# A change to a kernel

A Trainium2 kernel in raw Bass. Each change is traced through the code before it is run; then its result is given, and at the end why.

## The inputs

The reference program's inputs, by name, type and shape:

~~~text
r_bottom_output: float32 [2048, 128]
ids: int32 [2048, 26]
tbl_0: float32 [1250, 128]
tbl_1: float32 [12500, 128]
tbl_2: float32 [1250, 128]
tbl_3: float32 [12500, 128]
tbl_4: float32 [125000, 128]
tbl_5: float32 [1250, 128]
tbl_6: float32 [1000, 128]
tbl_7: float32 [1250, 128]
tbl_8: float32 [12500, 128]
tbl_9: float32 [1250, 128]
tbl_10: float32 [12500, 128]
tbl_11: float32 [12500, 128]
tbl_12: float32 [1250, 128]
tbl_13: float32 [12500, 128]
tbl_14: float32 [1000, 128]
tbl_15: float32 [12500, 128]
tbl_16: float32 [12500, 128]
tbl_17: float32 [1000, 128]
tbl_18: float32 [1250, 128]
tbl_19: float32 [1250, 128]
tbl_20: float32 [1000, 128]
tbl_21: float32 [1000, 128]
tbl_22: float32 [1250, 128]
tbl_23: float32 [1250, 128]
tbl_24: float32 [1250, 128]
tbl_25: float32 [1250, 128]
W_top1: float32 [479, 512]
b_top1: float32 [512]
W_top2: float32 [512, 256]
b_top2: float32 [256]
W_top3: float32 [256, 1]
~~~

## The kernel

This version passes the check below.

~~~python
import concourse.bass as bass
import numpy as np
from concourse import mybir
from contextlib import ExitStack
P = 128
BATCH = 2048
TILES = BATCH // P
D = 128
TABLES = 26
SLOTS = TABLES + 1
PAD = 32
NG = SLOTS - 1
HALF = SLOTS // 2
PAIRS = SLOTS * (SLOTS - 1) // 2
N1, N2 = 512, 256
C1 = N1 // P
PARTS = 2
GATHERED = 16
EXTRA = 2
HOT = TABLES - GATHERED
HOT_BASE = HOT - EXTRA
FOUR = 4
BLOCKS = P // PAD
TILE_COLUMNS = BLOCKS * GATHERED // FOUR
BOTTOM_SLOT = GATHERED + EXTRA
ROWS = 128
RING = 5
TURNED = 2
SHARING = 2
KEPT = 17
STAGES = 5
ONEHOTS = 6
BOTTOMS = 6
PIECE_MAX = 4
BITE = 2
RUNS = 2
THIRDS = [0, 21, 43, 64]
SPLIT_STEPS = 3
GROUPS_PER_BANK = 16
CHUNKS = [min(P, PAIRS - P * c) for c in range(-(-PAIRS // P))]
TAKEN = [8, 9, 9, 10, 9, 10, 9]
GROUPS = len(TAKEN)
STARTS = [sum(TAKEN[:n]) for n in range(GROUPS + 1)]
GROUP_OF = [n for n in range(GROUPS) for _ in range(TAKEN[n])]
WIDE = PAD * max(TAKEN)
UNITS = BLOCKS * TILES
LAST = UNITS - 2 * BLOCKS
THIRD = 2
HOTS = [HOT_BASE] + [HOT] * (GROUPS - 1)
FIRST = [sum(HOTS[:n]) for n in range(GROUPS + 1)]
ORDER = [list(range(HOTS[n])) if n < 2 else list(range(HOT))[::-1] for n in range(GROUPS)]
LOOKUPS = [(n, u) for n in range(GROUPS) for u in ORDER[n]]
LEAD = 4
SIDE = UNITS
STREAM = [0, 1, SIDE] + list(range(2, UNITS))
HEAD_TURNS = {1: 0, 2: 1, 4: SIDE, 6: 2, 7: 3}
TURN_FROM, TURN_TO = 10, UNITS - BLOCKS
BY_DMA = list(range(TURN_FROM, TURN_TO))
DIRECT = [n for n in STREAM if n not in BY_DMA]
NTH = {n: k for order in (DIRECT, BY_DMA) for k, n in enumerate(order)}
MOVED = {n: k + 1 for k, n in enumerate(STREAM)}
JOBS = [(2 * m, 2 * m + 1) for m in range(TILES // 2 - 1)] + [(TILES - 2,), (TILES - 1,)]
JOB_OF = {t: (g, tiles.index(t)) for g, tiles in enumerate(JOBS) for t in tiles}
def fold_rows(k):
    ends = [0] + [-(-(HALF + P * (c + 1)) // NG) for c in range(len(CHUNKS) - 1)] + [HALF + 1]
    return ends[k], ends[k + 1]
def hot_slot(u):
    return BOTTOM_SLOT + 1 + u if u < HOT_BASE else GATHERED + u - HOT_BASE
def pieces(chunks, most):
    return list(range(0, chunks, most)) + [chunks]
def kept(begin, end):
    out = []
    while begin < end:
        stop = min(end, (begin // KEPT + 1) * KEPT)
        out.append((begin, stop, slice(begin % KEPT, begin % KEPT + stop - begin)))
        begin = stop
    return out
def pick(rows):
    order = sorted(range(TABLES), key=lambda f: (rows[f], f))
    return order[:HOT], sorted(order[HOT:])
def features(hot, gathered):
    return [1 + f for f in gathered + hot[HOT_BASE:]] + [0] + [1 + f for f in hot[:HOT_BASE]]
def pair_row(a, b):
    f, g = min(a, b), max(a, b)
    return f * SLOTS - f * (f + 1) // 2 + g - f - 1
def folded_pairs():
    out = []
    for e in range(HALF, HALF + PAIRS):
        r, c = e // NG, e % NG
        if c >= HALF - r:
            out.append((HALF - r, c + 1))
        else:
            out.append((HALF + r, HALF + 1 + r + c))
    return out
def build(nc, table, rows_in, side_in, hot_ids, hot_tables, bottom_t, w1, b1, w2, row_vecs, out):
    fp32, fp32r, i16, i32 = mybir.dt.float32, mybir.dt.float32r, mybir.dt.int16, mybir.dt.int32
    ALU = mybir.AluOpType
    ACT = mybir.ActivationFunctionType
    HC = [t.shape[1] // D for t in hot_tables]
    HC_MAX = max(HC)
    PIECE = [pieces(c, PIECE_MAX) for c in HC]
    BITES = [pieces(c, BITE) for c in HC]
    FIRST_PIECE = [sum(len(p) - 1 for p in PIECE[:u]) for u in range(HOT + 1)]
    PIECE_OF = [(u, h) for u in range(HOT) for h in range(len(PIECE[u]) - 1)]
    ASKED = [(i, u, h) for i, (n, u) in enumerate(LOOKUPS) for h in range(len(BITES[u]) - 1)]
    FIRST_ASKED = [sum(1 for i, u, h in ASKED if LOOKUPS[i][0] < n) for n in range(GROUPS)]
    ASKED_AT = {(i, h): p for p, (i, u, h) in enumerate(ASKED)}
    LATE_PIECES = list(range(FIRST_PIECE[HOT_BASE], FIRST_PIECE[HOT]))
    PER_STEP = -(-len(LATE_PIECES) // SPLIT_STEPS)
    PRODUCTS = [[PARTS * sum(HC[u] for u in order[:k]) for k in range(len(order) + 1)] for order in ORDER]
    with ExitStack() as ctx:
        def sb(name, shape, dt=fp32):
            return ctx.enter_context(nc.sbuf_tensor(name, shape, dt))
        def ps(name, shape, dt=fp32):
            return ctx.enter_context(nc.psum_tensor(name, shape, dt))
        def sem(name):
            return ctx.enter_context(nc.semaphore(name))
        ident = sb("ident", [P, P])
        rows_sb = sb("rows_sb", [P, (TILES + 1) * TILE_COLUMNS], i32)
        side_sb = sb("side_sb", [P, 2 * FOUR], i32)
        idx = rows_sb[:, TILE_COLUMNS:(TILES + 1) * TILE_COLUMNS]
        X = sb("X", [P, RING, BLOCKS, D])
        planes = sb("planes", [P, TURNED, BLOCKS, 2, D], i16)
        turned = sb("turned", [P, TURNED, 2 * BLOCKS, P], i16)
        XT = sb("XT", [P, KEPT, PAD, SLOTS])
        ids_wide = sb("ids_wide", [ROWS, HOT, WIDE], i16)
        row_number = sb("row_number", [P, HC_MAX], i16)
        row_value = sb("row_value", [P, HC_MAX])
        minus_number = sb("minus_number", [P, HC_MAX], i16)
        minus_value = sb("minus_value", [P, HC_MAX])
        stage_sb = sb("stage_sb", [ROWS, STAGES * PIECE_MAX * D])
        stage = [stage_sb[:, PIECE_MAX * D * s:PIECE_MAX * D * (s + 1)] for s in range(STAGES)]
        tab = [sb(f"tab{u}", [ROWS, PARTS, HC[u] * D], fp32r) for u in range(HOT)]
        onehot = [sb(f"onehot{s}", [ROWS, BITE, WIDE], fp32r) for s in range(ONEHOTS)]
        bottomT = sb("bottomT", [P, BOTTOMS, P])
        Z = sb("Z", [P, NG, PAD])
        side = Z[:].rearrange("p g f -> p (g f)")[:, 0:FOUR * D].rearrange("p (k d) -> p k d", k=FOUR)
        folded = sb("folded", [P, HALF + 1, NG])
        fill_mask = sb("fill_mask", [P, HALF - 1, HALF - 1])
        w1_sb = sb("w1_sb", [P, len(CHUNKS) + 1, N1])
        w2_sb = sb("w2_sb", [P, C1, N2])
        b1_sb = sb("b1_sb", [P, C1])
        vec_sb = sb("vec_sb", [P, 2, N2])
        h1T = stage_sb[:, 0:C1 * 2 * P].rearrange("p (c s) -> p c s", c=C1)
        zt_at = [C1 * 2 * P + len(CHUNKS) * 2 * P * s for s in range(3)]
        ZT = [stage_sb[:, zt_at[s]:zt_at[s + 1]].rearrange("p (c t s) -> p c t s", t=2, s=P) for s in range(2)]
        h2 = sb("h2", [P, N2])
        y = sb("y", [P, TILES])
        distance = turned[:].rearrange("p s k r -> p (s k r)").bitcast(fp32)[:, 0:WIDE]
        xt_ps = ps("xt_ps", [P, 512])
        gram_ps = ps("gram_ps", [P, 2, 512])
        hot_ps = [ps(f"hot_ps{b}", [P, 512]) for b in range(2)]
        zt_ps = ps("zt_ps", [P, 512])
        h2_ps = ps("h2_ps", [P, 512])
        h1_ps = ps("h1_ps", [P, 512])
        rows_head_in = sem("rows_head_in")
        rows_loaded = sem("rows_loaded")
        side_loaded = sem("side_loaded")
        idx_head_ready = sem("idx_head_ready")
        idx_ready = sem("idx_ready")
        side_ready = sem("side_ready")
        side_gathered = sem("side_gathered")
        gathered = [sem(f"gathered{g}") for g in range(RING)]
        ids_first_in = sem("ids_first_in")
        ids_low_in = sem("ids_low_in")
        ids_high_in = sem("ids_high_in")
        stage_in = [sem(f"stage_in{s}") for s in range(STAGES)]
        bottom_in = [sem(f"bottom_in{s}") for s in range(BOTTOMS // 2)]
        w1_in = sem("w1_in")
        w2_in = sem("w2_in")
        b1_in = sem("b1_in")
        vecs_in = sem("vecs_in")
        ident_zero = sem("ident_zero")
        ident_ready = sem("ident_ready")
        mask_ones = sem("mask_ones")
        mask_ready = sem("mask_ready")
        rows_counted = sem("rows_counted")
        row_values = sem("row_values")
        minus_counted = sem("minus_counted")
        minus_values = sem("minus_values")
        distance_ready = sem("distance_ready")
        onehot_shared = sem("onehot_shared")
        pads_zero = sem("pads_zero")
        zt_pads_zero = sem("zt_pads_zero")
        part0 = sem("part0")
        part1 = sem("part1")
        onehot_ready = sem("onehot_ready")
        piece_used = sem("piece_used")
        hot_full = sem("hot_full")
        hot_placed = sem("hot_placed")
        bottom_placed = sem("bottom_placed")
        planes_ready = sem("planes_ready")
        xt_full = sem("xt_full")
        turned_in = [sem(f"turned_in{s}") for s in range(TURNED)]
        xt_moved = sem("xt_moved")
        gram_full = sem("gram_full")
        z_ready = sem("z_ready")
        last_copied = sem("last_copied")
        last_folded = sem("last_folded")
        last_turned = sem("last_turned")
        last_moved = sem("last_moved")
        folded_high = sem("folded_high")
        folded_all = sem("folded_all")
        zt_full = sem("zt_full")
        zt_moved = sem("zt_moved")
        h1_full = sem("h1_full")
        h1_moved = sem("h1_moved")
        h2_full = sem("h2_full")
        h2_moved = sem("h2_moved")
        prod_done = sem("prod_done")
        y_out = sem("y_out")
        block = ctx.enter_context(nc.Block())
        def wait(eng, s, value):
            if value > 0:
                eng.wait_ge(s, value)
        def hot_bank(i):
            if i < FIRST[THIRD]:
                return hot_ps[i % 2]
            return (hot_ps[0], hot_ps[1], xt_ps)[(i - FIRST[THIRD]) % 3]
        def width(n):
            return PAD * TAKEN[n]
        def last_bank(c):
            return (zt_ps, gram_ps[:, 0, :], gram_ps[:, 1, :])[c]
        def h2_half(t):
            return h2_ps[:, N2 * (t % 2):N2 * (t % 2 + 1)]
        def h1_bank(g, c):
            if g < len(JOBS) - 1:
                return h1_ps[:, 2 * P * (c % 2):2 * P * (c % 2) + P * len(JOBS[g])]
            return (h1_ps, hot_ps[0], hot_ps[1], xt_ps)[c][:, 0:P]
        def slice_of(b, begin=0, end=RUNS):
            n = GROUP_OF[b] + 1
            if n == GROUPS:
                return n, 0, 0
            at = RUNS * (b - STARTS[n - 1])
            slices = RUNS * TAKEN[n - 1]
            return n, PRODUCTS[n][-1] * (at + begin) // slices, PRODUCTS[n][-1] * (at + end) // slices
        def ended(b):
            n, low, high = slice_of(b)
            return [FIRST[n] + k for k in range(HOTS[n % GROUPS]) if low < PRODUCTS[n % GROUPS][k + 1] <= high]
        def placed_in(b):
            early = STARTS[GROUP_OF[b] + 2] - KEPT if GROUP_OF[b] + 2 <= GROUPS else 0
            if b < early:
                return []
            if b == early:
                return [i for k in range(STARTS[GROUP_OF[b]], b + 1) for i in ended(k)]
            return ended(b)
        def pieces_ended(b):
            n, low, high = slice_of(b)
            return [ASKED_AT[FIRST[n] + k, h] for k, u in enumerate(ORDER[n % GROUPS]) for h in range(len(BITES[u]) - 1)
                    if low < PRODUCTS[n % GROUPS][k] + PARTS * BITES[u][h + 1] <= high]
        def is_shared(p):
            i, u, h = ASKED[p]
            return LOOKUPS[i][0] < SHARING and h == 1 and i > 0
        def shared_until(p):
            return sum(1 for k in range(p) if is_shared(k))
        def is_last(p):
            i, u, h = ASKED[p]
            return h == len(BITES[u]) - 2
        def asked_of(q):
            u, k = PIECE_OF[q]
            return [ASKED_AT[u, h] for h in range(len(BITES[u]) - 1) if PIECE[u][k] <= BITES[u][h] < PIECE[u][k + 1]]
        def wait_bottom(eng, t):
            eng.wait_ge(bottom_in[t // 2 % 3], 16 * (t // BOTTOMS + 1))
        @block.sync
        def _(sp):
            LOW = HOT // 2
            def turn(n):
                k = NTH[n]
                if k == 0:
                    sp.wait_ge(onehot_shared, shared_until(len(ASKED)))
                sp.wait_ge(planes_ready, k + 1)
                if k >= TURNED:
                    sp.wait_ge(xt_moved, MOVED[BY_DMA[k - TURNED]])
                sp.dma_start_transpose(turned[:, k % TURNED, :, :], planes[:, k % TURNED, :, :, :].rearrange("p k h d -> p (k h d)")
                                       ).then_inc(turned_in[k % TURNED], 16)
            def load_low_ids(n):
                sp.wait_ge(onehot_ready, ASKED_AT[FIRST[n - 1] + LOW, 0])
                if n <= SHARING:
                    sp.wait_ge(onehot_shared, shared_until(ASKED_AT[FIRST[n - 1] + LOW, 0]))
                sp.dma_start(ids_wide[:, 0:LOW, 0:width(n)],
                             hot_ids[n:n + 1, 0:LOW, 0:width(n)].to_broadcast([ROWS, LOW, width(n)])
                             ).then_inc(ids_low_in, 16)
            def load_high_ids(n):
                wait(sp, onehot_ready, ASKED_AT[FIRST[n], 0])
                if 0 < n <= SHARING:
                    sp.wait_ge(onehot_shared, shared_until(ASKED_AT[FIRST[n], 0]))
                sp.dma_start(ids_wide[:, LOW:HOTS[n], 0:width(n)],
                             hot_ids[n:n + 1, LOW:HOTS[n], 0:width(n)].to_broadcast([ROWS, HOTS[n] - LOW, width(n)])
                             ).then_inc(ids_high_in, 16)
            def load_piece(q):
                u, h = PIECE_OF[q]
                begin, end = PIECE[u][h], PIECE[u][h + 1]
                wait(sp, part1, q - STAGES + 1)
                sp.dma_start(stage[q % STAGES][:, 0:D * (end - begin)], hot_tables[u][:, D * begin:D * end]
                             ).then_inc(stage_in[q % STAGES], 16)
            def load_bottom(k):
                slot = k % (BOTTOMS // 2)
                if k >= BOTTOMS // 2:
                    sp.wait_ge(h1_full, C1 * (k - BOTTOMS // 2 + 1))
                    sp.wait_ge(bottom_placed, 2 * (k - BOTTOMS // 2 + 1))
                sp.dma_start(bottomT[:, 2 * slot:2 * slot + 2, :], bottom_t[:, 2 * k:2 * k + 2, :]
                             ).then_inc(bottom_in[slot], 16)
            sp.dma_start(rows_sb[:, 0:2 * TILE_COLUMNS], rows_in[:, 0:2 * TILE_COLUMNS]).then_inc(rows_head_in, 16)
            sp.dma_start(side_sb[:], side_in).then_inc(side_loaded, 16)
            for q in range(STAGES):
                load_piece(q)
            sp.dma_start(rows_sb[:, 2 * TILE_COLUMNS:], rows_in[:, 2 * TILE_COLUMNS:]).then_inc(rows_loaded, 16)
            load_high_ids(0)
            for q in range(STAGES, FIRST_PIECE[HOT_BASE]):
                load_piece(q)
            sp.dma_start(b1_sb[:], b1).then_inc(b1_in, 16)
            load_bottom(0)
            load_low_ids(1)
            for q in LATE_PIECES[0:PER_STEP]:
                load_piece(q)
            load_high_ids(1)
            for q in LATE_PIECES[PER_STEP:]:
                load_piece(q)
            load_bottom(1)
            load_bottom(2)
            sp.dma_start(w1_sb[:], w1).then_inc(w1_in, 16)
            sp.dma_start(w2_sb[:], w2).then_inc(w2_in, 16)
            sp.dma_start(vec_sb[:], row_vecs.to_broadcast([P, 2, N2])).then_inc(vecs_in, 16)
            for b in range(LAST):
                n = GROUP_OF[b]
                if b == STARTS[n + 1] - 3 and n + 2 < GROUPS:
                    load_low_ids(n + 2)
                if b == STARTS[n] and 0 < n < GROUPS - 1:
                    load_high_ids(n + 1)
                if b + LEAD in BY_DMA:
                    turn(b + LEAD)
                k = b // (2 * BLOCKS) + 1
                if b % (2 * BLOCKS) == 3 and BOTTOMS // 2 <= k < TILES // 2:
                    load_bottom(k)
            sp.wait_ge(prod_done, TILES)
            sp.dma_start(out, y[:]).then_inc(y_out, 16)
            sp.wait_ge(y_out, 16)
        @block.gpsimd
        def _(pool):
            pool.memset(ident[:], 0.0).then_inc(ident_zero, 1)
            pool.wait_ge(ident_zero, 1)
            pool.affine_select(out=ident[:], in_=ident[:], compare_op=ALU.not_equal, fill=1.0, base=0,
                               pattern=[[-1, P]], channel_multiplier=1).then_inc(ident_ready, 1)
            pool.iota(row_number[:], pattern=[[ROWS, HC_MAX]], base=0, channel_multiplier=1
                      ).then_inc(rows_counted, 1)
            pool.iota(minus_number[:], pattern=[[-ROWS, HC_MAX]], base=0, channel_multiplier=-1
                      ).then_inc(minus_counted, 1)
            pool.memset(fill_mask[:], 1.0).then_inc(mask_ones, 1)
            pool.wait_ge(mask_ones, 1)
            pool.affine_select(out=fill_mask[:], in_=fill_mask[:], compare_op=ALU.is_ge, fill=0.0,
                               base=HALF - 2, pattern=[[-1, HALF - 1], [-1, HALF - 1]], channel_multiplier=0
                               ).then_inc(mask_ready, 1)
            pool.wait_ge(idx_head_ready, 1)
            for n in STREAM:
                if n == BLOCKS:
                    pool.wait_ge(idx_ready, 1)
                if n == SIDE:
                    pool.wait_ge(side_ready, 1)
                    for k in range(FOUR):
                        pool.indirect_dma_start(side[:, k, :], None, table,
                                                bass.IndirectOffsetOnAxis(side_sb[:, k:k + 1], 0)
                                                ).then_inc(side_gathered, 16)
                    continue
                before = n - RING
                if before >= 0 and before in BY_DMA:
                    pool.wait_ge(planes_ready, NTH[before] + 1)
                elif before >= 0:
                    pool.wait_ge(xt_full, NTH[before] + 1)
                for k in range(FOUR):
                    column = FOUR * n + k
                    pool.indirect_dma_start(X[:, n % RING, k, :], None, table,
                                            bass.IndirectOffsetOnAxis(idx[:, column:column + 1], 0)
                                            ).then_inc(gathered[n % RING], 16)
        @block.tensor
        def _(pe):
            def transposes(n):
                if n not in DIRECT:
                    return
                if n == SIDE:
                    pe.wait_ge(side_gathered, 16 * FOUR)
                else:
                    pe.wait_ge(gathered[n % RING], 16 * FOUR * (n // RING + 1))
                if NTH[n] > 0:
                    pe.wait_ge(xt_moved, MOVED[DIRECT[NTH[n] - 1]])
                for k in range(FOUR):
                    rows = side[:, k, :] if n == SIDE else X[:, n % RING, k, :]
                    mm = pe.transpose(xt_ps[:, P * k:P * (k + 1)], rows, ident[:])
                mm.then_inc(xt_full, 1)
            def gram_wait(b):
                t, j = b // BLOCKS, b % BLOCKS
                n = GROUP_OF[b]
                if b == 0:
                    pe.wait_ge(pads_zero, 1)
                pe.wait_ge(xt_moved, max(MOVED[b], MOVED[SIDE]))
                if b == STARTS[n]:
                    pe.wait_ge(hot_placed, FIRST[n + 1])
                if j == 0:
                    pe.wait_ge(bottom_placed, t + 1)
                    wait(pe, z_ready, t)
            def strips(b, begin, end):
                if begin == 0:
                    gram_wait(b)
                if begin < PAD < end:
                    gram_wait(b + 1)
                for k in range(begin, end):
                    at_block, pos = b + k // PAD, PAD * (b % BLOCKS) + k
                    group, q = pos // 4, pos % 4
                    at = NG * (group % GROUPS_PER_BANK)
                    sample = XT[:, at_block % KEPT, k % PAD, :]
                    mm = pe.matmul(gram_ps[PAD * q:PAD * q + SLOTS, group // GROUPS_PER_BANK, at:at + NG],
                                   sample, sample[:, 1:SLOTS], start=True, stop=True)
                if begin < PAD <= end or end == 2 * PAD:
                    mm.then_inc(gram_full, 2 if begin < PAD and end == 2 * PAD else 1)
            def lookups(n, begin, end):
                for at in range(begin, end):
                    k = sum(1 for p in PRODUCTS[n][1:] if p <= at)
                    i, u = FIRST[n] + k, ORDER[n][k]
                    c, part = (at - PRODUCTS[n][k]) // PARTS, (at - PRODUCTS[n][k]) % PARTS
                    if at == PRODUCTS[n][k]:
                        wait(pe, hot_placed, i - (1 if i < FIRST[THIRD] + 2 else 2))
                    h = sum(1 for begin in BITES[u][1:] if begin <= c)
                    p = ASKED_AT[i, h]
                    if part == 0 and c == BITES[u][h]:
                        if n <= 1 and c in PIECE[u]:
                            pe.wait_ge(part0, FIRST_PIECE[u] + PIECE[u].index(c) + 1)
                            pe.wait_ge(part1, FIRST_PIECE[u] + PIECE[u].index(c) + 1)
                        pe.wait_ge(onehot_ready, p + 1)
                        if is_shared(p):
                            pe.wait_ge(onehot_shared, shared_until(p + 1))
                    mm = pe.matmul(hot_bank(i)[:, 0:width(n)], tab[u][:, part, D * c:D * (c + 1)],
                                   onehot[p % ONEHOTS][:, c - BITES[u][h], 0:width(n)],
                                   start=(c == 0 and part == 0), stop=(c == HC[u] - 1 and part == PARTS - 1))
                    if at + 1 == PRODUCTS[n][k + 1]:
                        mm.then_inc(hot_full, 1)
                    elif part == PARTS - 1 and c + 1 == BITES[u][h + 1]:
                        mm.then_inc(piece_used, 1)
            def z_transposes(t):
                if t == 0:
                    pe.wait_ge(zt_pads_zero, 1)
                pe.wait_ge(folded_all, t + 1)
                wait(pe, zt_moved, t)
                pairs = folded[:].rearrange("p r c -> p (r c)")[:, HALF:HALF + PAIRS]
                for c, k in enumerate(CHUNKS):
                    mm = pe.transpose(zt_ps[0:k, P * c:P * (c + 1)], pairs[:, P * c:P * c + k], ident[:])
                mm.then_inc(zt_full, 1)
            def layer1(g, c):
                tiles = JOBS[g]
                count = len(tiles)
                if c == 0:
                    if g == 0:
                        pe.wait_ge(w1_in, 16)
                    pe.wait_ge(zt_moved, tiles[-1] + 1)
                    wait_bottom(pe, tiles[0])
                if c % 2 == 0:
                    wait(pe, h1_moved, C1 * g + c)
                bottom = tiles[0] % BOTTOMS
                pe.matmul(h1_bank(g, c), w1_sb[:, len(CHUNKS), P * c:P * (c + 1)],
                          bottomT[:, bottom:bottom + count, :], start=True, stop=False)
                for j, k in enumerate(CHUNKS):
                    mm = pe.matmul(h1_bank(g, c), w1_sb[0:k, j, P * c:P * (c + 1)],
                                   ZT[g % 2][0:k, j, 0:count, :], start=False, stop=(j == len(CHUNKS) - 1))
                mm.then_inc(h1_full, 1)
            def bottoms_last(begin, end):
                g = len(JOBS) - 1
                wait_bottom(pe, TILES - 1)
                pe.wait_ge(h1_moved, C1 * g)
                pe.wait_ge(hot_placed, len(LOOKUPS))
                if end == C1:
                    pe.wait_ge(xt_moved, len(STREAM))
                for c in range(begin, end):
                    pe.matmul(h1_bank(g, c), w1_sb[:, len(CHUNKS), P * c:P * (c + 1)],
                              bottomT[:, (TILES - 1) % BOTTOMS, :], start=True, stop=False)
            def z_transpose_last(c):
                k = CHUNKS[c]
                pe.wait_ge(last_folded, c + 1)
                if c == 0:
                    pe.wait_ge(zt_moved, TILES - 1)
                pairs = folded[:].rearrange("p r c -> p (r c)")[:, HALF:HALF + PAIRS]
                pe.transpose(last_bank(c)[0:k, 0:P], pairs[:, P * c:P * c + k], ident[:]).then_inc(last_turned, 1)
            def layer1_last(c, j):
                g = len(JOBS) - 1
                k = CHUNKS[j]
                if c == 0:
                    pe.wait_ge(last_moved, j + 1)
                mm = pe.matmul(h1_bank(g, c), w1_sb[0:k, j, P * c:P * (c + 1)], ZT[g % 2][0:k, j, 0, :],
                               start=False, stop=(j == len(CHUNKS) - 1))
                if j == len(CHUNKS) - 1:
                    mm.then_inc(h1_full, 1)
            def layer2(t, begin=0, end=C1):
                g = JOB_OF[t][0]
                if t == 0:
                    pe.wait_ge(w2_in, 16)
                if begin == 0 and (t % 2 == 0 or t >= TILES - 2):
                    wait(pe, h2_moved, t)
                for c in range(begin, end):
                    pe.wait_ge(h1_moved, C1 * g + c + 1)
                    mm = pe.matmul(h2_half(t), h1T[:, c, P * (t % 2):P * (t % 2 + 1)], w2_sb[:, c, :],
                                   start=(c == 0), stop=(c == C1 - 1))
                if end == C1 and t >= TILES - 2:
                    mm.then_inc(h2_full, 1)
                elif end == C1 and t % 2 == 1:
                    mm.then_inc(h2_full, 2)
            def pair(b):
                t, j = b // BLOCKS, b % BLOCKS
                g = t // 2 - 1
                layers = g >= 0 and (t % 2 == 1 or j > 0)
                early = b + LEAD < TURN_FROM
                lookups(*slice_of(b))
                strips(b, THIRDS[0], THIRDS[1])
                if layers and t % 2 == 0:
                    layer1(g, 0)
                    layer1(g, 1)
                elif layers and j == 0:
                    layer1(g, 2)
                    layer1(g, 3)
                elif layers:
                    layer2(2 * g)
                    layer2(2 * g + 1)
                else:
                    lookups(*slice_of(b + 1, 0, 1))
                if early:
                    transposes(b + LEAD)
                strips(b, THIRDS[1], THIRDS[2])
                lookups(*slice_of(b + 1, 0 if layers else 1, RUNS))
                strips(b, THIRDS[2], THIRDS[3])
                if j == 0 and t > 0:
                    z_transposes(t - 1)
                if early:
                    transposes(b + 1 + LEAD)
            def last_blocks():
                b, t = LAST, TILES - 2
                pe.wait_ge(hot_placed, 1 + max(i for i in range(len(LOOKUPS)) if hot_bank(i) is xt_ps))
                strips(b, THIRDS[0], THIRDS[1])
                transposes(b + 4)
                strips(b, THIRDS[1], THIRDS[2])
                z_transposes(t - 1)
                strips(b, THIRDS[2], THIRDS[3])
                layer1(len(JOBS) - 3, 0)
                layer1(len(JOBS) - 3, 1)
                b += 2
                strips(b, THIRDS[0], THIRDS[1])
                transposes(b + 3)
                strips(b, THIRDS[1], THIRDS[2])
                layer1(len(JOBS) - 3, 2)
                layer1(len(JOBS) - 3, 3)
                strips(b, THIRDS[2], THIRDS[3])
                transposes(b + 4)
                layer2(t - 2)
                layer2(t - 1)
                b, t = LAST + BLOCKS, TILES - 1
                strips(b, THIRDS[0], THIRDS[1])
                z_transposes(t - 1)
                strips(b, THIRDS[1], THIRDS[2])
                layer1(len(JOBS) - 2, 0)
                layer1(len(JOBS) - 2, 1)
                strips(b, THIRDS[2], THIRDS[3])
                transposes(b + 3)
                layer1(len(JOBS) - 2, 2)
                strips(b + 2, 0, PAD)
                layer1(len(JOBS) - 2, 3)
                bottoms_last(0, C1 - 1)
                strips(b + 3, 0, PAD)
                layer2(t - 1, 0, C1 - 1)
                z_transpose_last(0)
                layer2(t - 1, C1 - 1, C1)
                z_transpose_last(1)
                bottoms_last(C1 - 1, C1)
                for c in range(C1):
                    layer1_last(c, 0)
                z_transpose_last(2)
                for c in range(C1):
                    for j in range(1, len(CHUNKS)):
                        layer1_last(c, j)
                layer2(t)
            pe.wait_ge(ident_ready, 1)
            for u in range(HOT_BASE):
                lookups(0, PRODUCTS[0][u], PRODUCTS[0][u + 1])
                if u in HEAD_TURNS:
                    transposes(HEAD_TURNS[u])
            for b in range(0, LAST, 2):
                pair(b)
            last_blocks()
        def move_direct(eng, copy, b):
            eng.wait_ge(xt_full, NTH[b] + 1)
            if b == SIDE:
                copy(XT[:, 0:2 * BLOCKS, :, GATHERED:GATHERED + EXTRA],
                     xt_ps[:].rearrange("d (k b s) -> d b s k", k=EXTRA, s=PAD)).then_inc(xt_moved, 1)
                return
            wait(eng, gram_full, b - KEPT + 1)
            copy(XT[:, b % KEPT, :, 0:GATHERED].rearrange("d s (k f) -> d s k f", f=FOUR),
                 xt_ps[:].rearrange("d (k s f) -> d s k f", s=PAD, f=FOUR)).then_inc(xt_moved, 1)
        def move_turned(eng, copy, b):
            slot = NTH[b] % TURNED
            words = XT[:].bitcast(i16).rearrange("d b s (f h) -> d b s f h", h=2)
            eng.wait_ge(turned_in[slot], 16 * (NTH[b] // TURNED + 1))
            wait(eng, gram_full, b - KEPT + 1)
            for h in range(2):
                moved = copy(words[:, b % KEPT, :, 0:GATHERED, h].rearrange("d s (k f) -> d s k f", f=FOUR),
                             turned[:, slot, h::2, :].rearrange("d k (s f) -> d s k f", f=FOUR))
            moved.then_inc(xt_moved, 1)
        @block.vector
        def _(dve):
            def one_hot(p):
                if p >= len(ASKED):
                    return
                i, u, h = ASKED[p]
                n = LOOKUPS[i][0]
                if p == 0:
                    dve.wait_ge(ids_first_in, 16)
                k = i - FIRST[n]
                if h == 0 and k == (1 if n == 0 else 0):
                    dve.wait_ge(ids_low_in, 16 * (n + 1))
                if k == HOT // 2 and h == 0:
                    dve.wait_ge(ids_high_in, 16 * (n + 1))
                before = p - ONEHOTS
                if before >= 0 and is_last(before):
                    dve.wait_ge(hot_full, ASKED[before][0] + 1)
                elif before >= 0:
                    dve.wait_ge(piece_used, sum(1 for k in range(before + 1) if not is_last(k)))
                for c in range(BITES[u][h], BITES[u][h + 1] - (1 if is_shared(p) else 0)):
                    compared = dve.tensor_scalar(onehot[p % ONEHOTS][:, c - BITES[u][h], 0:width(n)],
                                                 ids_wide[:, k, 0:width(n)], row_value[:, c:c + 1], None, ALU.is_equal)
                compared.then_inc(onehot_ready, 1)
            def z_transpose(t):
                dve.wait_ge(gram_full, BLOCKS * (t + 1))
                wait(dve, folded_all, t)
                dve.transpose(Z[:].rearrange("p g (b m) -> p g b m", b=2),
                              gram_ps[:, :, 0:NG * GROUPS_PER_BANK].rearrange("p b (m g) -> p g b m", g=NG)
                              ).then_inc(z_ready, 1)
            def fold(t):
                dve.wait_ge(z_ready, t + 1)
                wait(dve, zt_full, t)
                dve.tensor_copy(folded[:], Z[:, :, HALF::-1].rearrange("p g f -> p f g")).then_inc(folded_high, 1)
                dve.wait_ge(folded_high, t + 1)
                first = PAD * (HALF - 1) + HALF + 1 + PAD + 1
                low = Z[:].rearrange("p g f -> p (g f)")[:, first:first + (PAD + 1) * (HALF - 1)]
                dve.copy_predicated(folded[:, 1:HALF, 0:HALF - 1], fill_mask[:].bitcast(i32),
                                    low.rearrange("p (r c) -> p r c", c=PAD + 1)[:, :, 0:HALF - 1]
                                    ).then_inc(folded_all, 1)
            def fold_last(k):
                begin, end = fold_rows(k)
                if k == 0:
                    dve.wait_ge(z_ready, TILES)
                    dve.wait_ge(zt_full, TILES - 1)
                dve.tensor_copy(folded[:, begin:end, :],
                                Z[:, :, HALF::-1].rearrange("p g f -> p f g")[:, begin:end, :]).then_inc(last_copied, 1)
                dve.wait_ge(last_copied, k + 1)
                first = PAD * (HALF - 1) + HALF + 1 + PAD + 1
                low = Z[:].rearrange("p g f -> p (g f)")[:, first:first + (PAD + 1) * (HALF - 1)]
                low = low.rearrange("p (r c) -> p r c", c=PAD + 1)
                r, e = max(begin, 1), min(end, HALF)
                dve.copy_predicated(folded[:, r:e, 0:HALF - 1], fill_mask[:, r - 1:e - 1, :].bitcast(i32),
                                    low[:, r - 1:e - 1, 0:HALF - 1]).then_inc(last_folded, 1)
            def move_zt(t):
                g, at = JOB_OF[t]
                dve.wait_ge(zt_full, t + 1)
                if t == 0:
                    dve.wait_ge(part1, FIRST_PIECE[HOT])
                wait(dve, h1_full, C1 * (g - 1))
                dve.tensor_copy(ZT[g % 2][:, :, at, :],
                                zt_ps[:, 0:len(CHUNKS) * P].rearrange("p (c s) -> p c s", s=P)).then_inc(zt_moved, 1)
            def layer3(t):
                if t == 0:
                    dve.wait_ge(vecs_in, 16)
                dve.wait_ge(h2_full, t + 1 if t >= TILES - 2 else t + 2 - t % 2)
                wait(dve, prod_done, t)
                dve.tensor_tensor(h2[:], h2_half(t), vec_sb[:, 0, :], ALU.add).then_inc(h2_moved, 1)
                dve.wait_ge(h2_moved, t + 1)
                dve.scalar_tensor_tensor(h2[:], h2[:], 0.0, vec_sb[:, 1, :], ALU.max, ALU.mult,
                                         accum_out=y[:, t:t + 1]).then_inc(prod_done, 1)
            def split_second(q):
                u, h = PIECE_OF[q]
                at = slice(D * PIECE[u][h], D * PIECE[u][h + 1])
                dve.wait_ge(part0, q + 1)
                dve.tensor_tensor(tab[u][:, 1, at], stage[q % STAGES][:, 0:at.stop - at.start], tab[u][:, 0, at],
                                  ALU.subtract).then_inc(part1, 1)
            def step(b):
                t, j = b // BLOCKS, b % BLOCKS
                if j == 0 and t > 0:
                    z_transpose(t - 1)
                if j == 2 and 0 < t < TILES - 2:
                    move_zt(t - 1)
                freed = pieces_ended(b)
                for p in freed[:1]:
                    one_hot(p + ONEHOTS)
                if 3 <= t < TILES - 2 and t % 2 == 1 and j == 3:
                    layer3(t - 3)
                for p in freed[1:]:
                    one_hot(p + ONEHOTS)
                if j == 0 and t > 0:
                    fold(t - 1)
                for q in LATE_PIECES[PER_STEP * b:PER_STEP * (b + 1)]:
                    split_second(q)
                if t >= 4 and t % 2 == 0 and j == 0:
                    if t == TILES - 2:
                        move_zt(t - 1)
                    layer3(t - 3)
                if t == TILES - 1 and j == 0:
                    move_zt(t - 1)
                    layer3(t - 3)
                    layer3(t - 2)
            chunks = idx.rearrange("p (t c) -> p t c", t=TILES)
            starts = rows_sb[:, 0:TILE_COLUMNS].rearrange("p (t c) -> p t c", t=1)
            dve.wait_ge(rows_head_in, 16)
            dve.tensor_tensor(chunks[:, 0:1, :], chunks[:, 0:1, :], starts, ALU.add).then_inc(idx_head_ready, 1)
            dve.wait_ge(rows_counted, 1)
            dve.tensor_copy(row_value[:], row_number[:]).then_inc(row_values, 1)
            dve.wait_ge(minus_counted, 1)
            dve.tensor_copy(minus_value[:], minus_number[:]).then_inc(minus_values, 1)
            dve.wait_ge(row_values, 1)
            for q in range(FIRST_PIECE[HOT_BASE]):
                if q == FIRST_PIECE[1]:
                    dve.wait_ge(side_loaded, 16)
                    dve.tensor_tensor(side_sb[:, 0:FOUR], side_sb[:, 0:FOUR], side_sb[:, FOUR:2 * FOUR], ALU.add
                                      ).then_inc(side_ready, 1)
                    dve.wait_ge(rows_loaded, 16)
                    dve.tensor_tensor(chunks[:, 1:, :], chunks[:, 1:, :],
                                      starts.to_broadcast([P, TILES - 1, TILE_COLUMNS]), ALU.add).then_inc(idx_ready, 1)
                for p in asked_of(q):
                    one_hot(p)
                split_second(q)
            dve.memset(gram_ps[:], 0.0).then_inc(pads_zero, 1)
            dve.wait_ge(mask_ready, 1)
            for p in range(FIRST_ASKED[1], FIRST_ASKED[1] + ONEHOTS):
                one_hot(p)
            for b in range(TILES * BLOCKS):
                step(b)
            z_transpose(TILES - 1)
            for k in range(len(CHUNKS)):
                fold_last(k)
            layer3(TILES - 2)
            layer3(TILES - 1)
        @block.scalar
        def _(act):
            def move(n):
                if n in DIRECT:
                    move_direct(act, nc.scalar.copy, n)
                else:
                    move_turned(act, nc.scalar.copy, n)
            def split_words(n):
                if n not in BY_DMA:
                    return
                k = NTH[n]
                act.wait_ge(gathered[n % RING], 16 * FOUR * (n // RING + 1))
                if k >= TURNED:
                    act.wait_ge(turned_in[k % TURNED], 16 * (k // TURNED))
                act.copy(planes[:, k % TURNED, :, :, :],
                         X[:, n % RING, :, :].bitcast(i16).rearrange("p k (d h) -> p k h d", h=2)
                         ).then_inc(planes_ready, 1)
            def place_hot(i):
                n, u = LOOKUPS[i]
                act.wait_ge(hot_full, i + 1)
                wait(act, gram_full, STARTS[n + 1] - KEPT)
                for begin, end, at in kept(STARTS[n], STARTS[n + 1]):
                    columns = slice(PAD * (begin - STARTS[n]), PAD * (end - STARTS[n]))
                    placed = act.copy(XT[:, at, :, hot_slot(u)],
                                      hot_bank(i)[:, columns].rearrange("d (b s) -> d b s", s=PAD))
                placed.then_inc(hot_placed, 1)
            def place_bottom(t):
                if t == TILES:
                    return
                wait(act, gram_full, BLOCKS * (t + 1) - KEPT)
                wait_bottom(act, t)
                bottoms = bottomT[:, t % BOTTOMS, :].rearrange("d (q g) -> d g q", q=4)
                for begin, end, at in kept(BLOCKS * t, BLOCKS * (t + 1)):
                    rows = slice(PAD // 4 * (begin - BLOCKS * t), PAD // 4 * (end - BLOCKS * t))
                    placed = act.copy(XT[:, at, :, BOTTOM_SLOT].rearrange("d b (g q) -> d (b g) q", q=4), bottoms[:, rows, :])
                placed.then_inc(bottom_placed, 1)
            def relu(g, c):
                tiles = JOBS[g]
                act.wait_ge(h1_full, C1 * g + (c + 1 if g == len(JOBS) - 1 else c - c % 2 + 2))
                if c == 0:
                    wait(act, h2_full, tiles[0] if len(tiles) == 2 else tiles[0] - 1)
                if g == 0 and c == 0:
                    act.wait_ge(part1, FIRST_PIECE[HOT])
                at = P * (tiles[0] % 2)
                act.activation(h1T[:, c, at:at + P * len(tiles)], h1_bank(g, c), ACT.Relu,
                               bias=b1_sb[:, c:c + 1]).then_inc(h1_moved, 1)
            def split_first(q):
                u, h = PIECE_OF[q]
                at = slice(D * PIECE[u][h], D * PIECE[u][h + 1])
                act.wait_ge(stage_in[q % STAGES], 16 * (q // STAGES + 1))
                act.copy(tab[u][:, 0, at], stage[q % STAGES][:, 0:at.stop - at.start]).then_inc(part0, 1)
            def relus(t, j):
                g = t // 2 - 1
                if g < 0 or t >= TILES - 2:
                    return
                if t % 2 == 0 and j == 3:
                    relu(g, 0)
                    relu(g, 1)
                if t % 2 == 1 and j == 1:
                    relu(g, 2)
                    relu(g, 3)
            def step(b):
                t, j = b // BLOCKS, b % BLOCKS
                relus(t, j)
                placed = placed_in(b)
                for i in placed[:1]:
                    if i not in ended(b):
                        place_hot(i)
                split_words(b + LEAD)
                for i in placed[1:]:
                    if i not in ended(b):
                        place_hot(i)
                for p in pieces_ended(b):
                    if is_last(p) and ASKED[p][0] in placed:
                        place_hot(ASKED[p][0])
                    one_hot_share(p + ONEHOTS)
                if j == 2:
                    place_bottom(t + 1)
                for q in LATE_PIECES[PER_STEP * b:PER_STEP * (b + 1)]:
                    split_first(q)
                if b + LEAD < TURN_FROM:
                    move(b + LEAD)
                if b + LEAD - 1 in BY_DMA:
                    move(b + LEAD - 1)
            def last_blocks():
                b = LAST
                for n in range(b + LEAD - 1, TURN_TO):
                    move(n)
                place_bottom(TILES - 1)
                move(b + 4)
                relu(len(JOBS) - 3, 0)
                relu(len(JOBS) - 3, 1)
                move(b + 5)
                relu(len(JOBS) - 3, 2)
                relu(len(JOBS) - 3, 3)
                move(b + 6)
                relu(len(JOBS) - 2, 0)
                relu(len(JOBS) - 2, 1)
                move(b + 7)
                relu(len(JOBS) - 2, 2)
                relu(len(JOBS) - 2, 3)
                for k in range(len(CHUNKS)):
                    act.wait_ge(last_turned, k + 1)
                    act.copy(ZT[(len(JOBS) - 1) % 2][0:CHUNKS[k], k, 0, :], last_bank(k)[0:CHUNKS[k], 0:P]
                             ).then_inc(last_moved, 1)
                for c in range(C1):
                    relu(len(JOBS) - 1, c)
            LOW = HOT // 2
            act.dma_start(ids_wide[:, 0:1, 0:width(0)], hot_ids[0:1, 0:1, 0:width(0)].to_broadcast([ROWS, 1, width(0)])
                          ).then_inc(ids_first_in, 16)
            act.dma_start(ids_wide[:, 1:LOW, 0:width(0)],
                          hot_ids[0:1, 1:LOW, 0:width(0)].to_broadcast([ROWS, LOW - 1, width(0)])
                          ).then_inc(ids_low_in, 16)
            act.memzero(zt_ps[:]).then_inc(zt_pads_zero, 1)
            def one_hot_share(p):
                if p >= len(ASKED) or not is_shared(p):
                    return
                i, u, h = ASKED[p]
                n, c = LOOKUPS[i][0], BITES[u][h + 1] - 1
                if n == 0 and u == 1:
                    act.wait_ge(minus_values, 1)
                if u == (1 if n == 0 else 0):
                    act.wait_ge(ids_low_in, 16 * (n + 1))
                if u == HOT // 2:
                    act.wait_ge(ids_high_in, 16 * (n + 1))
                before = p - ONEHOTS
                if before >= 0 and is_last(before):
                    act.wait_ge(hot_full, ASKED[before][0] + 1)
                elif before >= 0:
                    act.wait_ge(piece_used, sum(1 for k in range(before + 1) if not is_last(k)))
                wait(act, onehot_shared, shared_until(p))
                act.activation(distance[:, 0:width(n)], ids_wide[:, u, 0:width(n)], ACT.Abs, bias=minus_value[:, c:c + 1]
                               ).then_inc(distance_ready, 1)
                act.wait_ge(distance_ready, shared_until(p) + 1)
                act.activation(onehot[p % ONEHOTS][:, c - BITES[u][h], 0:width(n)], distance[:, 0:width(n)], ACT.Relu,
                               bias=1.0, scale=-1.0).then_inc(onehot_shared, 1)
            for u in range(HOT_BASE):
                for q in range(FIRST_PIECE[u], FIRST_PIECE[u + 1]):
                    split_first(q)
                    for p in asked_of(q):
                        one_hot_share(p)
                if u > 0:
                    place_hot(u - 1)
                if u - 1 in HEAD_TURNS:
                    move(HEAD_TURNS[u - 1])
            for p in range(FIRST_ASKED[1], FIRST_ASKED[1] + ONEHOTS - 1):
                one_hot_share(p)
            place_hot(HOT_BASE - 1)
            if HOT_BASE - 1 in HEAD_TURNS:
                move(HEAD_TURNS[HOT_BASE - 1])
            one_hot_share(FIRST_ASKED[1] + ONEHOTS - 1)
            act.wait_ge(b1_in, 16)
            place_bottom(0)
            for b in range(LAST):
                step(b)
            last_blocks()
def kernel(**inputs):
    import numpy as _np
    import concourse.bacc as _bacc
    from concourse import mybir as _mybir
    from concourse.bass_utils import run_bass_kernel_spmd as _run
    tables = [_np.asarray(inputs[f"tbl_{f}"]) for f in range(TABLES)]
    hot, rest = pick([t.shape[0] for t in tables])
    ids = _np.asarray(inputs["ids"])
    pos = _np.arange(P)
    lane = PAD * (pos % 4) + pos // 4
    sample = lane[None, :] * TILES + _np.arange(TILES)[:, None]
    listed = rest + hot[HOT_BASE:]
    begins = _np.cumsum([0] + [tables[f].shape[0] for f in listed])[:-1].astype(_np.int32)
    wanted = ids[sample][:, :, rest].reshape(TILES, BLOCKS, PAD, GATHERED // FOUR, FOUR)
    columns = wanted.transpose(2, 4, 0, 1, 3).reshape(P, TILES * TILE_COLUMNS)
    starts = _np.tile(begins[:GATHERED].reshape(GATHERED // FOUR, FOUR).T, (PAD, BLOCKS))
    side = ids[sample][0:2, :, hot[HOT_BASE:]].transpose(1, 2, 0).reshape(P, FOUR)
    side_starts = _np.tile(_np.repeat(begins[GATHERED:], 2), (P, 1))
    hot_ids = _np.zeros((GROUPS, HOT, WIDE), _np.int16)
    blocks = ids[sample][:, :, hot].reshape(TILES * BLOCKS, PAD, HOT)
    for n in range(GROUPS):
        hot_ids[n, :HOTS[n], :PAD * TAKEN[n]] = blocks[STARTS[n]:STARTS[n + 1]].reshape(-1, HOT).T[ORDER[n]]
    feature = features(hot, rest)
    pairs = [pair_row(feature[a], feature[b]) for a, b in folded_pairs()]
    order = pairs + [0] * (P * len(CHUNKS) - PAIRS) + [PAIRS + d for d in range(D)]
    w1 = _np.asarray(inputs["W_top1"])[order].reshape(len(CHUNKS) + 1, P, N1).transpose(1, 0, 2)
    host = {
        "table": _np.concatenate([tables[f] for f in listed], axis=0),
        "rows": _np.concatenate([starts, columns], axis=1),
        "side": _np.concatenate([side, side_starts], axis=1).astype(_np.int32),
        "hot_ids": hot_ids,
        "bottom_t": _np.asarray(inputs["r_bottom_output"]).reshape(P, TILES, D).transpose(2, 1, 0),
        "w1": w1,
        "b1": _np.asarray(inputs["b_top1"]).reshape(C1, P).T,
        "w2": _np.asarray(inputs["W_top2"]).reshape(C1, P, N2).transpose(1, 0, 2),
        "vecs": _np.stack([_np.asarray(inputs["b_top2"]), _np.asarray(inputs["W_top3"])[:, 0]])[None],
    }
    for u, f in enumerate(hot):
        padded = _np.pad(tables[f], ((0, -tables[f].shape[0] % ROWS), (0, 0)))
        host[f"hot{u}"] = padded.reshape(-1, ROWS, D).transpose(1, 0, 2).reshape(ROWS, -1)
    nc = _bacc.Bacc("TRN2", target_bir_lowering=False, num_devices=1, dynamic_dma_scratch_size=2048)
    arrays, dram = {}, {}
    for name, a in host.items():
        a = _np.ascontiguousarray(a)
        arrays[f"in_{name}_dram"] = a
        dram[name] = nc.dram_tensor(f"in_{name}_dram", a.shape, _mybir.dt.from_np(a.dtype), kind="ExternalInput").ap()
    out = nc.dram_tensor("out_0_dram", (P, TILES), _mybir.dt.float32, kind="ExternalOutput").ap()
    build(nc, dram["table"], dram["rows"], dram["side"], dram["hot_ids"], [dram[f"hot{u}"] for u in range(HOT)],
          dram["bottom_t"], dram["w1"], dram["b1"], dram["w2"], dram["vecs"], out)
    r = _run(nc, [arrays], core_ids=[0])
    return _np.asarray(r.results[0]["out_0_dram"]).reshape(BATCH, 1)
~~~

## The check

Each version is built for the chip and then run in the instruction-level simulator with its race detector on. The run must end, and the outputs must be finite and agree with the reference within bounds. A version can fail by a data race, a semaphore race, a deadlock, NaN or inf, wrong values, a read of memory that it has not written, or a refusal by the build. The simulator fills memory that was never written with NaN and refuses most reads of bytes that still belong to an earlier tile.

## Change 1, to the kernel above

~~~diff
--- before.py
+++ after.py
@@ -506,7 +506,7 @@
                 layers = g >= 0 and (t % 2 == 1 or j > 0)
                 early = b + LEAD < TURN_FROM
                 lookups(*slice_of(b))
-                strips(b, THIRDS[0], THIRDS[1])
+                strips(b, 0, PAD)
                 if layers and t % 2 == 0:
                     layer1(g, 0)
                     layer1(g, 1)
@@ -516,13 +516,10 @@
                 elif layers:
                     layer2(2 * g)
                     layer2(2 * g + 1)
-                else:
-                    lookups(*slice_of(b + 1, 0, 1))
                 if early:
                     transposes(b + LEAD)
-                strips(b, THIRDS[1], THIRDS[2])
-                lookups(*slice_of(b + 1, 0 if layers else 1, RUNS))
-                strips(b, THIRDS[2], THIRDS[3])
+                lookups(*slice_of(b + 1))
+                strips(b, PAD, 2 * PAD)
                 if j == 0 and t > 0:
                     z_transposes(t - 1)
                 if early:
~~~

### Trace

1. The diff, all inside `pair(b)`:
   - Hunk 1: `strips(b, THIRDS[0], THIRDS[1])`, i.e. (0, 21), becomes `strips(b, 0, PAD)`, i.e. (0, 32). It touches reads of XT, writes of `gram_ps`, and the place of the `gram_full` increment.
   - Hunk 2a: the `else` branch with `lookups(*slice_of(b + 1, 0, 1))` goes. It touches `hot_ps`, `xt_ps`, `onehot` and `tab`.
   - Hunk 2b: strips (21, 43), a part of the lookups and strips (43, 64) become the whole `lookups(*slice_of(b + 1))`, then `strips(b, PAD, 2 * PAD)`, i.e. (32, 64).

2. Coverage of lookups. `slice_of(b + 1)` has defaults 0..RUNS, so all products of block b+1 run once. Before, layers pairs ran 0..2 in one go and the others ran 0..1 and 1..2. The order of products is the same, so `hot_full` and `piece_used` count alike.

3. `gram_full` counts. For (0, 32), `begin < PAD <= end` is 0 < 32 <= 32, so the increment is 1. For (32, 64), `end == 2 * PAD` holds and `begin < PAD` does not, so it is 1 again. That makes two per pair, as before. The first comes earlier than the old strip 43 and covers exactly block b. The counts close.

4. Could the new order deadlock? Strips 21..31 need only what `gram_wait(b)` already asked. In pairs 0, 2 and 4 `transposes(b + 4)` now precedes the first half of lookups(b+1). It waits for the move of b+3, made in ACT `step(b - 1)`, whose own waits reach only products of slice b-1 and earlier. Lookups of b+1 need placements from earlier slices, whose `gram_full` demands are met no later than before. No cycle appears.

5. Which `gram_wait` calls remain? `strips` calls `gram_wait(b)` if `begin == 0` and `gram_wait(b + 1)` if `begin < PAD < end`. Old (21, 43): 21 < 32 < 43 is true. New (0, 32): 32 < 32 is false. New (32, 64): 32 < 32 is false. So `gram_wait(b + 1)` is never called for any odd block up to 55. The lost waits are `xt_moved >= MOVED[b+1]`, and `hot_placed >= FIRST[n+1]` where b+1 is a group start. The `j == 0` waits do not apply to odd blocks.

6. Do other waits stand in at the head? Pair 0: `transposes(4)` waits for the move of 3, which covers block 1, and `gram_wait(0)` waits for group 0's placements. Pair 2: `transposes(6)` covers block 3. Pair 4: `transposes(8)` covers block 5, and its later `transposes(9)` waits for the move of 8, which covers block 7. Pair 8: `hot_placed >= 18` is met by ACT in step 7, after the move of 9 in step 5. These first trips close.

7. Middle trip: STARTS is 0, 8, 17, 26, 36, 45, 55, 64. The odd starts are 17, 45 and 55. FIRST is 0, 8, 18, 28, and so on, so block 17 needs lookups 18..27 placed: `hot_placed >= 28`. Lookup 27 ends in slice 16, and ACT places it in `step(16)`: `act.copy(XT[:, at, :, hot_slot(u)], ...)` for blocks 17..25, the first at ring slot 0.

8. What does PE wait for in pair 16 before reading `XT[:, 17 % 17, ...]`? `gram_wait(16)` is in group 1 and asks no new `hot_placed`; `bottom_placed >= 5` comes from step 14. `lookups` of slice 17 starts at i = 28 and waits `hot_placed >= 26`. Reaching 28 needs i = 30 to start within the first ninth of ten lookups taken largest first, so it does not. `layers` is false at t = 4, j = 0. `z_transposes(3)` comes after the strips. DVE's one-hot waits hang on `hot_full` and `piece_used`, which say nothing of ACT's copy.

9. So the strips of block 17 read XT slot 0 while ACT's copy of lookup 27 writes it, with no ordering. The Trainium skill's overview says engines run in parallel and synchronize only through semaphores. The same hole stands at 45 and 55. The move of odd blocks from 11 on in step b-2 is covered only incidentally by hot-bank waits, which a long lookup spanning blocks can fail to give.

10. Last trip: pair 54 holds block 55, same gap. `last_blocks` keeps (21, 43), and its single strips use begin 0, so it is intact.

11. Weighing: there is no cycle and no count error. The slots read hold older finite data from block 0, so NaN is unlikely. Wrong values may also follow from timing, but the missing order exists on every schedule and the race detector should meet it first. Forecast: a data race on XT between PE strips and ACT placement or move.

Verdict before the run: it fails with a data race (chance of passing: 3 in 100).

### Result

The version failed with a data race.

~~~text
RaceCondition: Single-core race (core 0)
READ(XT) without proper synchronization with prior op WRITE(XT) which is Activation instruction #139, but this READ is only synchronized with Activation instructions through #135.
Prior Instruction I-7006 : ACT TensorCopy wait:S[gram_full]>=9 out=[dt.float32@XT_set+20:[[14688, 128], [27, 288]]] in=[dt.float32@xt_ps_set:[[512, 128], [1, 288]]]  update:S[hot_placed]++1
Current Instruction I-2624 :  PE Matmult out=[dt.float32@gram_ps_set+208:[[1024, 27], [1, 26]]] in=[dt.float32@XT_set+1:[[14688, 128], [1, 26]], dt.float32@XT_set:[[14688, 128], [1, 27]]] start_tensor_calc=True stop_tensor_calc=True tile_size=(128, 32) tile_position=(0, 0) 
~~~

## Trying a fix

Steps 5 to 9 found this. Gram column 208 is 8 * 26, block 17's first strip in pair 16. `XT_set+20` from `xt_ps`, waiting `gram_full` 9 = 26 - 17, is lookup 26. `strips` must call `gram_wait(b + 1)` when begin equals PAD, for every pair.

~~~diff
--- before.py
+++ after.py
@@ -401,5 +401,5 @@
                 if begin == 0:
                     gram_wait(b)
-                if begin < PAD < end:
+                if begin <= PAD < end:
                     gram_wait(b + 1)
                 for k in range(begin, end):
~~~

The (32, 64) call now waits for the odd block's move and, at blocks 17, 45 and 55, for its group's placements. Calls (21, 43) keep their wait, and (0, 32) adds none. The added risk is a deadlock, but the needed copies belong to slices already issued, and `gram_full` for block b is raised before `lookups` of b+1. Counts stay equal. An order that the old interleaving gave by chance is the remaining, small risk. Chance of passing: 93 in 100.

The patched version passed the check.

The run confirms that the wait restored in `strips` cures the fault without undoing the new order; the patched version was not run on a chip. It adds no wait beyond the one lost, and since the test sits in the helper it mends every pair together, 45 and 55 included, though no run tested those alone. "`strips` must call" is too strong: any wait for the same counts ahead of these reads would serve.

## Why change 1 failed

The rule is in the Trainium skill's overview page: engines run in parallel and order each other only by semaphores. Before the change, the range (21, 43) contained `PAD` strictly inside it, so `begin < PAD < end` held and TensorE waited for the odd block's move and its group's placements before strip 32. The new ranges (0, 32) and (32, 64) only touch `PAD`, so that wait went, and nothing ordered ACT's copy of lookup 26 before the strips of block 17. A chip could multiply stale slots (not run).

The trace in hindsight. The forecast was right, by the real cause. Step 5 decided it, finding `gram_wait(b + 1)` uncalled; steps 7 and 8 took it to block 17. Step 8's `hot_placed` 26 leaves both lookups 26 and 27 open; the trace named 27, the message reports 26.

Step 4 is false for its first trip: "the move of b+3, made in ACT `step(b - 1)`". For b = 0 block 3 is moved in ACT's head, by `move(HEAD_TURNS[HOT_BASE - 1])`, with `HEAD_TURNS[7]` = 3. The absence of a deadlock stands, and the patched version ran to its end. Step 9 is also too broad in saying that the moves of odd blocks from 11 on are covered only by hot-bank waits. In odd tiles from t = 3, `layer1(g, 2)` or `layer2(2 * g)` runs between the two strips calls and waits for `h1_moved` from `relus` in ACT `step(b - 1)`, which follows the move in `step(b - 2)`. In even tiles no `h1_moved` wait covers that move, and the missing `hot_placed` wait is not made good by it.

The failing run settles block 17. The holes at 45 and 55 follow from the same code but are not named by the message, and the lost moves of step 9 stay unshown.

To carry over. When a loop range is recut in a kernel whose helper issues waits by testing its range bounds, evaluate each test with the new bounds, for waits and increments separately. Here the increment survived the cut at `PAD` and the wait did not.
